# A change to a kernel

A Trainium2 kernel in Tile. Each change is traced through the code before it is run; then its result is given, and at the end why.

## The inputs

The reference program's inputs, by name, type and shape:

~~~text
L0_attn_x: float32 [2, 2048, 256]
L0_attn_Wq: float32 [3, 256, 256]
L0_attn_bq: float32 [3, 256]
L0_attn_Wk: float32 [3, 256, 256]
L0_attn_bk: float32 [3, 256]
L0_attn_Wv: float32 [3, 256, 256]
L0_attn_bv: float32 [3, 256]
L0_attn_Wo: float32 [3, 256, 256]
L0_attn_bo: float32 [3, 256]
L0_attn_omega: float32 [3, 16, 8]
L0_attn_ln1_g: float32 [3, 256]
L0_attn_ln1_b: float32 [3, 256]
L0_attn_ln2_g: float32 [3, 256]
L0_attn_ln2_b: float32 [3, 256]
L0_attn_W1: float32 [3, 256, 1024]
L0_attn_bf1: float32 [3, 1024]
L0_attn_W2: float32 [3, 1024, 256]
L0_attn_bf2: float32 [3, 256]
L0_ffn_wqkv: float32 [2, 256, 1536]
L0_ffn_q_scale: float32 [2, 64]
L0_ffn_k_scale: float32 [2, 64]
L0_ffn_wo: float32 [2, 512, 256]
L0_ffn_ln_g: float32 [2, 256]
L0_ffn_ln_b: float32 [2, 256]
L0_ffn_w1: float32 [2, 256, 1364]
L0_ffn_b1: float32 [2, 1364]
L0_ffn_w2: float32 [2, 682, 256]
L0_ffn_b2: float32 [2, 256]
L0_c: float32 [2, 256]
L0_wmod: float32 [256, 1536]
~~~

## The kernel

This version passes the check below. Parts that the changes do not touch are left out, as marked.

~~~python
from contextlib import ExitStack
import concourse.bass as bass
import concourse.tile as tile
from concourse import mybir
from concourse._compat import with_exitstack
F32 = mybir.dt.float32
AF = mybir.ActivationFunctionType
ALU = mybir.AluOpType
AX = mybir.AxisListType
PSUM = bass.MemoryType.PSUM
P = 128
KT = 2
TB = 512
NCH = TB // P
TA = 256
NCA = TA // P
EPS = 1e-5
C_ID, C_CAUS, C_MEAN, C_NH, C_HM, C_HM2, C_WIN, C_END = 0, 128, 256, 384, 512, 520, 536, 792
V_C = 0
V_A = 4
VA = {"bq": 0, "bk": 2, "bo": 4, "g1": 6, "b1": 8, "g2": 10, "b2": 12, "bf1": 14, "bf2": 22}
VA_N = 24
V_F = V_A + 3 * VA_N
VF = {"lg": 0, "lb": 2, "b1a": 4, "b1g": 10, "b2": 16}
VF_N = 18
V_END = V_F + 2 * VF_N
HID_CH = [128] * 5 + [42]
@with_exitstack
def block_kernel(ctx: ExitStack, tc: tile.TileContext, t: dict, out: bass.AP):
    nc = tc.nc
    x_in = t["x"]
    B, S, D = x_in.shape
    NB = S // TB
    LA = t["Wq"].shape[0]
    DFF = t["W1"].shape[2]
    NF = DFF // P
    LF = t["wqkv"].shape[0]
    INNER = t["wo"].shape[1]
    HID = t["w2"].shape[1]
    NH = 8
    const = ctx.enter_context(tc.tile_pool(name="const", bufs=1))
    xdram = ctx.enter_context(tc.tile_pool(name="xdram", bufs=1, space=bass.MemoryType.DRAM))
    vec = const.tile([P, V_END], F32, name="vec")
    nc.sync.dma_start(vec, t["vecs"])
    cst = const.tile([P, C_END], F32, name="cst")
    nc.sync.dma_start(cst, t["consts"])
    ident = cst[:, C_ID : C_ID + P]
# ... lines 48 to 53 left out
    eps_t = const.tile([P, 1], F32, name="eps_t")
    nc.gpsimd.memset(eps_t, EPS)
    eps_d = const.tile([P, 1], F32, name="eps_d")
    nc.gpsimd.memset(eps_d, 16e-6)
    mhalf = const.tile([P, 16], F32, name="mhalf")
    nc.gpsimd.memset(mhalf, -0.5)
    mod = const.tile([P, 6, KT, B], F32, name="mod")
    omt = const.tile([P, LA, 2, 4, 2, 8], F32, name="omt")
    bvb = const.tile([P, LA, D], F32, name="bvb")
# ... lines 63 to 66 left out
    NROW = R_G0 + 4 * B
    nc.scalar.preload_act_table_set("natural_log_exp_and_others")
    done = set()
    def planned(jobs, at_once):
        jobs, live, held, now, count = iter(jobs), [], {}, 0.0, 0
        while True:
            while len(live) < at_once:
                g = next(jobs, None)
                if g is None:
                    break
                live.append([now, count, g, None, None])
                count += 1
            if not live:
                return
            e = min(
                e[:2] + [e] for e in live
                if held.get(e[3], e) is e and (e[4] is None or e[4] in done)
            )[2]
            if e[3]:
                held[e[3]] = e
            step = next(e[2], None)
            keep = step[2] if step and len(step) > 2 else None
            for k in [k for k, o in held.items() if o is e and k != keep]:
                del held[k]
            if step is None:
                live.remove(e)
                continue
            now = max(now, e[0]) + step[0]
            e[0] = now + step[1]
            e[3:] = list(step[2:]) + [None] * (4 - len(step))
    def woven(chains):
        chains, live, newest = iter(chains), [], None
        coming = next(chains, None)
        while coming or live:
            if coming and (newest is None or newest not in live or newest[1] >= coming[1]):
                newest = [coming[0], 0]
                live.append(newest)
                coming = next(chains, None)
            for e in list(live):
                e[1] += 1
                if next(e[0], live) is live:
                    live.remove(e)
    def parked(name, shape):
        return {
            (b, n): xdram.tile(shape, F32, tag=f"{name}{b}{n}", name=f"{name}{b}{n}")
            for b in range(B)
            for n in range(NB)
        }
    xmid = parked("x", [P, NCH, D])
    hmid = parked("h", [P, KT, TB])
    shared = ctx.enter_context(tc.tile_pool(name="wAF", bufs=1))
    ROOM = 3072
    nt = S // P
    NFH = len(HID_CH)
    def load_attn(l):
        wqkv = shared.tile([P, ROOM], F32, tag="wa0", name="wqkv").rearrange("p (k n) -> p k n", k=KT)
        nc.sync.dma_start(wqkv, t["wqkv"][l].rearrange("(k p) n -> p k n", p=P))
        room = shared.tile([P, ROOM], F32, tag="wb0", name="rsn_wo")
        rsn = room[:, : nt * P].rearrange("p (t i d) -> p t i d", i=2, d=64)
        nc.scalar.dma_start(rsn, t["rope_s"])
        room2 = shared.tile([P, ROOM], F32, tag="wa1", name="rc_qks")
# ... lines 128 to 135 left out
    def scale_tables(rc, rsn, qks):
        for hf in range(2):
            nc.gpsimd.tensor_tensor(
                rsn[:, :, :, 32 * hf : 32 * hf + 32],
                rsn[:, :, :, 32 * hf : 32 * hf + 32],
                qks[:, :, 32 * (1 - hf) : 32 * (1 - hf) + 32].unsqueeze(1).to_broadcast([P, nt, 2, 32]),
                ALU.mult,
            )
        nc.vector.tensor_tensor(rc, rc, qks.unsqueeze(1).to_broadcast([P, nt, 2, 64]), ALU.mult)
    AW, GW = HID_CH[0] * (NFH - 1), HID_CH[-1]
    G_AT = 64
    def load_mlp(l):
        W1W = 2 * AW + G_AT + GW
        w1 = shared.tile([P, ROOM], F32, tag="wb1", name="w1")[:, : KT * W1W].rearrange(
            "p (k n) -> p k n", k=KT
        )
        src = t["w1"][l].rearrange("(k p) n -> p k n", p=P)
        nc.gpsimd.memset(w1[:, :, 2 * AW + GW : 2 * AW + G_AT], 0.0)
        for dst, at, w in (
            (0, 0, AW), (AW, HID, AW), (2 * AW, AW, GW), (2 * AW + G_AT, HID + AW, GW)
        ):
            nc.sync.dma_start(w1[:, :, dst : dst + w], src[:, :, at : at + w])
        return w1
    def load_w2(pool, l):
        w2 = pool.tile([P, NFH, D], F32, tag="w2", name="w2")
        nc.scalar.dma_start(
            w2[:, : NFH - 1, :], t["w2"][l, :AW, :].rearrange("(k p) n -> p k n", p=P)
        )
        nc.scalar.dma_start(w2[:GW, NFH - 1, :], t["w2"][l, AW:, :])
        return w2
    attn_w, mlp_w = {}, {}
    with ExitStack() as c1:
        wp = c1.enter_context(tc.tile_pool(name="wA", bufs=1))
        psum = c1.enter_context(tc.tile_pool(name="psA", bufs=1, space=PSUM))
        brow = wp.tile([P, NROW, D], F32, name="brow")
        hp = c1.enter_context(tc.tile_pool(name="hA", bufs=3))
        work = c1.enter_context(tc.tile_pool(name="workA", bufs=2))
        def load_x(b, n):
            xin = work.tile([P, NCA, D], F32, tag="xin", name="xin", bufs=3)
            nc.sync.dma_start(
                xin, x_in[b, n * TA : (n + 1) * TA, :].rearrange("(c p) d -> p c d", p=P)
            )
            return xin
        def mm_tile(name):
            return psum.tile([P, TB], F32, tag="mm", name=name, bufs=3)
        with tc.tile_pool(name="pro", bufs=1) as pro:
            wmod = pro.tile([P, KT, 6 * D], F32, name="wmod")
# ... lines 183 to 185 left out
            om_rep = pro.tile([P, LA, 8], F32, name="om_rep")
            for h in range(8):
                nc.gpsimd.dma_start(om_rep[16 * h : 16 * h + 16], t["omega"].rearrange("l d m -> d l m"))
            W = {}
            for l in range(LA):
                pool = shared if l < 2 else wp
                wa = pool.tile([P, ROOM], F32, tag=f"wa{l}", name=f"wa{l}")
                wb = pool.tile([P, ROOM], F32, tag=f"wb{l}", name=f"wb{l}")
# ... lines 194 to 207 left out
            sg = pro.tile([P, KT * B], F32, name="sg")
# ... lines 209 to 212 left out
            cols = pro.tile([P, NROW, KT], F32, name="cols")
            def col(i, *parts):
                op = parts[2] if len(parts) > 2 else ALU.add
                if len(parts) == 1:
                    nc.vector.tensor_copy(cols[:, i, :], parts[0])
                else:
                    nc.vector.tensor_tensor(cols[:, i, :], parts[0], parts[1], op)
            def va(l, name):
                o = V_A + l * VA_N + VA[name]
                return vec[:, o : o + KT]
            def spread(lo, hi):
                for i in range(lo, hi, 2):
                    wide = pro.tile([P, 2 * KT, P], F32, tag="wide", name="wide", bufs=2)
# ... lines 226 to 242 left out
            pm = mm_tile("pm")
# ... lines 244 to 255 left out
            for i in (2, 5):
                sgn = pro.tile([P, KT, B], F32, name=f"sgn{i}")
                nc.vector.tensor_scalar(sgn, mod[:, i], 0.0, 2.0, ALU.is_ge, ALU.mult)
                nc.vector.tensor_scalar(sgn, sgn, -1.0, None, ALU.add)
                neg = pro.tile([P, KT, B], F32, name=f"neg{i}")
# ... lines 261 to 287 left out
        rp = c1.enter_context(tc.tile_pool(name="rA", bufs=2))
        fp = c1.enter_context(tc.tile_pool(name="featA", bufs=2))
        sp = c1.enter_context(tc.tile_pool(name="smallA", bufs=2))
        def normed(src):
            mv = sp.tile([P, NCA, 2], F32, tag="mv", name="mv")
            for c in range(NCA):
                bs = sp.tile([P, 6], F32, tag="bs", name="bs")
                nc.vector.bn_stats(bs, src[:, c, :])
                nc.vector.bn_aggr(mv[:, c, :], bs)
            rs = sp.tile([P, NCA], F32, tag="rs", name="rs")
            nc.scalar.activation(rs, mv[:, :, 1], AF.Ln, bias=eps_t)
            nc.scalar.activation(rs, rs, AF.Exp, scale=-0.5)
            dn = work.tile([P, NCA, D], F32, tag="dn", name="dn", bufs=3)
# ... lines 301 to 304 left out
            return dn
        def turned(dn, dst, gain, bias):
            tp = mm_tile("ntp").rearrange("p (k c) -> p k c", k=KT)
            for kt in range(KT):
                for c in range(NCA):
                    nc.tensor.transpose(
                        tp[:, kt, c * P : (c + 1) * P], dn[:, c, kt * P : (kt + 1) * P], ident
                    )
            for kt in range(KT):
                nc.scalar.activation(dst[:, kt, :], tp[:, kt, :], AF.Identity, bias=bias(kt), scale=gain(kt))
        def scaled(dn, gi, bi, plus=None):
            r = work.tile([P, NCA, D], F32, tag="res", name="res", bufs=6)
            add = brow[:, bi, :].unsqueeze(1).to_broadcast([P, NCA, D])
            if plus is not None:
                nc.gpsimd.tensor_tensor(plus, plus, add, ALU.add)
                add = plus
            nc.gpsimd.tensor_tensor(r, dn, brow[:, gi, :].unsqueeze(1).to_broadcast([P, NCA, D]), ALU.mult)
            nc.gpsimd.tensor_tensor(r, r, add, ALU.add)
            return r
        state = {}
        zsum = {}
        zero = rp.tile([P, 1], F32, tag="zero", name="zero", bufs=1)
        nc.gpsimd.memset(zero, 0.0)
        par = rp.tile([P, 2], F32, tag="par", name="par", bufs=1)
        nc.vector.tensor_reduce(par, hmask.rearrange("p (i q) -> p q i", q=2), AX.X, ALU.add)
        vpads = [
            rp.tile([P, NCA, 8, 4, 16], F32, tag=f"vp{i}", name=f"vp{i}", bufs=1) for i in range(2)
# ... lines 332 to 335 left out
        def favor_layer(b, n, l, h, hres):
            va = V_A + l * VA_N
            def v(name, i=0):
                return vec[:, va + VA[name] + i : va + VA[name] + i + 1]
            xs = {}
            for wn, bn in (("Wq", "bq"), ("Wk", "bk")):
                pq = mm_tile("pq").rearrange("p (g c) -> p g c", g=KT)
# ... lines 343 to 351 left out
                xs[wn] = fp.tile([P, 2, KT, TA], F32, tag="xs", name="xs", bufs=2)
# ... lines 353 to 378 left out
            for wn in ("Wq", "Wk"):
# ... lines 380 to 391 left out
                ft = fp.tile([P, KT, TA], F32, tag=f"f{wn}", name="ft", bufs=1)
# ... lines 393 to 395 left out
            qe = sp.tile([P, KT, 2, TA], F32, tag="qe", name="qe", bufs=1)
# ... lines 397 to 399 left out
            z = fp.tile([P, KT, TA], F32, tag="z", name="z", bufs=1)
# ... lines 401 to 410 left out
            zsum[b, l] = sp.tile([P, KT], F32, tag=f"z{b}{l}", name="zl")
# ... lines 412 to 417 left out
            ktm = fp.tile([P, NCA, KT, P], F32, tag="ktm", name="ktm", bufs=1)
            nc.scalar.copy(ktm, tk)
            def scores(c):
                cs = slice(c * P, (c + 1) * P)
                scs = [psum.tile([P, KT, 2, P], F32, tag="sc", name="sc", bufs=4) for _ in range(4)]
# ... lines 423 to 429 left out
                for i in range(4):
                    am = sp.tile([P, 2 * KT, P], F32, tag="att", name="att", bufs=8)
# ... lines 432 to 450 left out
            sm = sp.tile([P, NCA, KT, P], F32, tag="sum", name="sum", bufs=1)
# ... lines 452 to 460 left out
            else:
                half = sp.tile([P, KT, P], F32, tag="stm", name="sth")
# ... lines 463 to 469 left out
            rb = fp.tile([P, KT, TA], F32, tag="rb", name="rb", bufs=1)
# ... lines 471 to 473 left out
            nd = mm_tile("nd").rearrange("p (g c) -> p g c", g=KT)
            def from_states(c, first):
                for g in range(KT):
                    nc.tensor.matmul(
                        nd[:, g, c * P : (c + 1) * P],
                        states[c][:, g, :],
                        qf[:, g, c * P : (c + 1) * P],
                        start=first and g == 0,
                        stop=False,
                        skip_group_check=True,
                    )
            def from_values(c, first):
                for g in range(KT):
                    for q in range(2):
# ... lines 488 to 506 left out
            if old is None:
                state[b, l] = sp.tile([P, KT, P], F32, tag=f"st{b}{l}", name="st", bufs=1)
            nc.gpsimd.tensor_tensor(state[b, l], states[1], sm[:, 1], ALU.add)
            aT = fp.tile([P, KT, TA], F32, tag="aT", name="aT", bufs=1)
            nc.vector.tensor_tensor(aT, nd, rb, ALU.mult)
            yield 3.0, 1.2
            s = work.tile([P, NCA, D], F32, tag="s", name="s1")
            po = mm_tile("po").rearrange("p (c d) -> p c d", c=NCA)
# ... lines 515 to 527 left out
            h1 = hp.tile([P, KT, TA], F32, tag="h1", name="h1", bufs=3)
# ... lines 529 to 531 left out
            acc = psum.tile([P, NCA, D], F32, tag="acc", name="acc", bufs=1)
            fr = {}
            for f in range(NF + 1):
                if f < NF:
                    pf = psum.tile([P, TA], F32, tag="sc", name="pf", bufs=4)
# ... lines 537 to 544 left out
                    fr[f] = fp.tile([P, TA], F32, tag="fr", name="fr", bufs=3)
# ... lines 546 to 558 left out
            s = work.tile([P, NCA, D], F32, tag="s", name="s2")
# ... lines 560 to 565 left out
            h2 = hp.tile([P, KT, TA], F32, tag="h", name="h2")
# ... lines 567 to 570 left out
        def next_weights():
            late.append(0)
            if len(late) == B:
                attn_w[0] = load_attn(0)
                mlp_w[0] = load_mlp(0)
            elif len(late) == 2 * B:
                scale_tables(*attn_w[0][1:4])
        late = []
        def favor_block(b, n):
            dn = normed(early.pop(b) if n == 0 else load_x(b, n))
            yield 0.0, 4.0
            h = hp.tile([P, KT, TA], F32, tag="h", name="h0")
# ... lines 583 to 591 left out
            x1 = scaled(h, R_GE + b, R_BE + b, load_x(b, n))
            at = n * NCA % NCH
            blk = b, n * TA // TB
            nc.sync.dma_start(xmid[blk][:, at : at + NCA, :], x1)
            dn = normed(x1)
            yield 0.0, 7.0
            hm = hp.tile([P, KT, TA], F32, tag="hm", name="hm", bufs=1)
            turned(dn, hm, lambda k: mod[:, 4, k, b : b + 1], lambda k: mod[:, 3, k, b : b + 1])
            nc.sync.dma_start(hmid[blk][:, :, at * P : at * P + TA], hm)
            yield 0.5, 0.0
        with tc.manual_schedule(engines={mybir.EngineType.PE}):
            planned([favor_block(b, n) for n in range(S // TA) for b in range(B)], 4)
    with ExitStack() as c2:
        strm = c2.enter_context(tc.tile_pool(name="strm", bufs=2 * B * NB))
        wp = c2.enter_context(tc.tile_pool(name="wF", bufs=1))
        work = c2.enter_context(tc.tile_pool(name="workF", bufs=8))
        ap_ = c2.enter_context(tc.tile_pool(name="attF", bufs=2))
        psum = c2.enter_context(tc.tile_pool(name="psF", bufs=1, space=PSUM))
        def mm2(name):
            return psum.tile([P, TB], F32, tag="mm", name=name, bufs=2)
        def new_stream(b, n, before):
            s = strm.tile([P, 2 * TB + 1], F32, tag="s", name=f"s_{b}_{n}")
            if before is None:
                nc.gpsimd.memset(s[:, TB : TB + 1], 0.0)
            else:
                nc.gpsimd.tensor_copy(s[:, TB : TB + 1], before[:, 2 * TB : 2 * TB + 1])
            return s
        def rows(s):
            return [s[:, :TB], s[:, TB + 1 :]]
        entry = {}
        for b in range(B):
            for n in range(NB):
                s = new_stream(b, n, entry.get((b, n - 1)))
                for kt in range(KT):
                    nc.sync.dma_start(rows(s)[kt], hmid[b, n][:, kt, :])
                entry[b, n] = s
        win_r = wp.tile([P, 2 * P], F32, name="win_r")
        for i in range(2):
            nc.gpsimd.tensor_copy(win_r[:, i * P : (i + 1) * P], win[:, (1 - i) * P : (2 - i) * P])
        w2s = {0: load_w2(wp, 0)}
        streams = [entry, {}]
        mids = [{}, {}]
        keys, vals = {}, {}
        def v(l, name, i=0, rows_=P):
            o = V_F + l * VF_N + VF[name] + i
            return vec[:rows_, o : o + 1]
        def attn_tile(l, b, n, c):
            cur, mid = streams[l], mids[l]
            wqkv, rc, rsn, _, wo = attn_w[l]
            if l > 0 and (b, n, c) == (0, 1, 0):
                mlp_w[l] = load_mlp(l)
                w2s[l] = load_w2(wp, l)
            s = cur[b, n]
            ti = n * NCH + c
            qk = work.tile([P, 2, NH, 64], F32, tag="w4", name="qk")
            vt = ap_.tile([P, INNER], F32, tag="v", name="vt", bufs=5)
            def project(i):
                pq = mm2("pqkv")
                for kt in range(KT):
                    nc.tensor.matmul(
                        pq,
                        s[:, kt * TB + c * P : kt * TB + (c + 1) * P],
                        wqkv[:, kt, i * INNER : (i + 1) * INNER],
                        start=(kt == 0),
                        stop=(kt == KT - 1),
                    )
                nc.scalar.copy(vt if i == 2 else qk[:, i].rearrange("p h d -> p (h d)"), pq)
            project(0)
            yield
            project(1)
            rot = work.tile([P, 2, NH, 64], F32, tag="w4", name="rot")
            for hf in range(2):
                lo, hi = 32 * hf, 32 * (1 - hf)
                nc.gpsimd.tensor_tensor(
                    rot[:, :, :, lo : lo + 32],
                    qk[:, :, :, hi : hi + 32],
                    rsn[:, ti, :, lo : lo + 32].unsqueeze(2).to_broadcast([P, 2, NH, 32]),
                    ALU.mult,
                )
            sq = work.tile([P, 2 * NH, 64], F32, tag="w4", name="sq")
            nc.scalar.activation(sq, qk.rearrange("p i h d -> p (i h) d"), AF.Square)
            ss = ap_.tile([P, 2 * NH], F32, tag="ss", name="ss")
            nc.vector.tensor_reduce(ss, sq, AX.X, ALU.add)
            nc.vector.tensor_scalar(ss, ss, 1e-24, None, ALU.max)
            nc.gpsimd.tensor_tensor(ss, ss, mhalf, ALU.pow)
            yield
            project(2)
            nc.vector.tensor_tensor(
                qk, qk, rc[:, ti].unsqueeze(2).to_broadcast([P, 2, NH, 64]), ALU.mult
            )
            nc.gpsimd.tensor_tensor(qk, qk, rot, ALU.add)
            yield
            qk3 = qk.rearrange("p i h d -> p (i h) d")
            nc.vector.tensor_tensor(qk3, qk3, ss.unsqueeze(2).to_broadcast([P, 2 * NH, 64]), ALU.mult)
            yield
            yield
            if ti == 0:
                keys[l, b] = ap_.tile([P, NH // 2, 4, P], F32, tag="kT", name="kT", bufs=1)
            kT = keys[l, b]
            qT = ap_.tile([P, NH // 2, P], F32, tag="qT", name="qT")
            for i in range(2):
                tp = psum.tile([P, NH // 2, P], F32, tag="tr", name="tp", bufs=3)
                flat = qk[:, i].rearrange("p h d -> p (h d)")
                for pr in range(NH // 2):
                    nc.tensor.transpose(tp[:, pr, :], flat[:, pr * P : (pr + 1) * P], ident)
                if i == 0:
                    nc.scalar.copy(qT, tp)
                else:
                    nc.vector.tensor_copy(kT[:, :, ti % 4, :], tp)
            vals[l, b, ti] = vt
            nj = 1 if ti == 0 else 2
            kw = nj * P
            at = ti % 4
            if nj == 1:
                around, slots, wm = [ti], slice(0, 1), win[:, P:]
            elif at == 0:
                around, slots, wm = [ti, ti - 1], slice(0, 4, 3), win_r
            else:
                around, slots, wm = [ti - 1, ti], slice(at - 1, at + 1), win
            yield
            if l > 0 and (b, ti) == (0, 0):
                nc.scalar.preload_act_table_set("natural_log_exp_and_others")
            mx = ap_.tile([P, NH], F32, tag="mx", name="mx")
            sm = ap_.tile([P, NH], F32, tag="sum", name="sum")
            probs = []
            for hg in range(2):
                pm = work.tile([P, 4, kw], F32, tag="w4", name="pm")
                probs.append(pm)
                sp_ = psum.tile([P, 2, TB], F32, tag="sim", name="sim", bufs=1)
                for pp in range(2):
                    pr = 2 * hg + pp
                    for par in range(2):
                        rs_ = slice(64 * par, 64 * par + 64)
                        nc.tensor.matmul(
                            sp_[:, par, pp * 256 : pp * 256 + kw],
                            qT[rs_, pr, :],
                            kT[rs_, pr, slots, :],
                            start=True,
                            stop=True,
                        )
                for pp in range(2):
                    for par in range(2):
                        hd = 4 * hg + 2 * pp + par
                        nc.vector.tensor_tensor_reduce(
                            pm[:, hd - 4 * hg, :],
                            sp_[:, par, pp * 256 : pp * 256 + kw],
                            wm,
                            1.0,
                            -3e38,
                            ALU.add,
                            ALU.max,
                            mx[:, hd : hd + 1],
                        )
                h4 = slice(4 * hg, 4 * hg + 4)
                nc.vector.tensor_scalar(mx[:, h4], mx[:, h4], -1.0, None, ALU.mult)
                for hd in range(4 * hg, 4 * hg + 4):
                    nc.scalar.activation(
                        pm[:, hd - 4 * hg, :],
                        pm[:, hd - 4 * hg, :],
                        AF.Exp,
                        bias=mx[:, hd : hd + 1],
                        accum_out=sm[:, hd : hd + 1],
                    )
                yield
            def turned(pr):
                tp = psum.tile([P, 2, nj, P], F32, tag="tr", name="ptp", bufs=3)
                for u in range(2):
                    for j in range(nj):
                        nc.tensor.transpose(
                            tp[:, u, j, :],
                            probs[pr // 2][:, 2 * (pr % 2) + u, j * P : (j + 1) * P],
                            ident,
                        )
                pT = ap_.tile([P, 2, nj, P], F32, tag="pT", name="pT", bufs=4)
                if pr % 2:
                    nc.vector.tensor_copy(pT, tp)
                else:
                    nc.scalar.copy(pT, tp)
                return pT
            av = psum.tile([P, NH // 2, P], F32, tag="av", name="av", bufs=1)
            def weigh(pr, pT):
                for j in range(nj):
                    for u in range(2):
                        hd = 2 * pr + u
                        nc.tensor.matmul(
                            av[64 * u : 64 * u + 64, pr, :],
                            vals[l, b, around[j]][:, hd * 64 : (hd + 1) * 64],
                            pT[:, u, j, :],
                            start=(j == 0),
                            stop=(j == nj - 1),
                            skip_group_check=True,
                        )
            pT = [turned(0), turned(1)]
            yield
            for pr in range(2):
                weigh(pr, pT[pr])
            pT = [turned(2), turned(3)]
            nc.vector.reciprocal(sm, sm)
            rr = ap_.tile([P, NH, 64], F32, tag="rr", name="rr", bufs=1)
            nc.gpsimd.tensor_copy(rr, sm.unsqueeze(2).to_broadcast([P, NH, 64]))
            yield
            for pr in range(2, 4):
                weigh(pr, pT[pr - 2])
            rt = psum.tile([P, NH // 2, P], F32, tag="tr", name="rt", bufs=3)
            for k in range(NH // 2):
                nc.tensor.transpose(
                    rt[:, k, :], rr[:, 2 * k : 2 * k + 2, :].rearrange("p h d -> p (h d)"), ident
                )
            rb = ap_.tile([P, NH // 2, P], F32, tag="rb", name="rb", bufs=1)
            nc.scalar.copy(rb, rt)
            oT = ap_.tile([P, NH // 2, P], F32, tag="oT", name="oT")
            nc.vector.tensor_tensor(oT, av, rb, ALU.mult)
            yield
            yield
            po = mm2("po2")[:, : KT * P].rearrange("p (m c) -> p m c", m=KT)
            for m in range(KT):
                for k in range(INNER // P):
                    nc.tensor.matmul(
                        po[:, m, :],
                        wo[:, k, m * P : (m + 1) * P],
                        oT[:, k, :],
                        start=(k == 0),
                        stop=(k == INNER // P - 1),
# ... lines 815 to 817 left out
            y = mid[b, n]
            cs = slice(c * P, (c + 1) * P)
            for m in range(KT):
                nc.vector.tensor_tensor(rows(y)[m][:, cs], po[:, m, :], rows(s)[m][:, cs], ALU.add)
            yield
            src = y[:, : 2 * TB].rearrange("p (k c) -> p k c", k=KT)[:, :, cs]
            def mean_of(a, name):
                both = ap_.tile([P, P], F32, tag="both", name="both")
                nc.gpsimd.tensor_tensor(both, a[:, 0, :], a[:, 1, :], ALU.add)
                m = mm2(name)[:, :P]
                nc.tensor.matmul(m, mean_w, both, start=True, stop=True)
                return m
            mean = mean_of(src, "mean")
            yield
            d = ap_.tile([P, KT, P], F32, tag="ln_d", name="ln_d")
            nc.vector.tensor_tensor(d, src, mean.unsqueeze(1).to_broadcast([P, KT, P]), ALU.subtract)
            sq2 = ap_.tile([P, KT, P], F32, tag="ln_sq", name="ln_sq")
            nc.scalar.activation(sq2, d, AF.Square)
            yield
            var = mean_of(sq2, "var")
            yield
            rs = ap_.tile([P, P], F32, tag="rs", name="ln_rs")
            nc.scalar.activation(rs, var, AF.Ln, bias=eps_t)
            nc.scalar.activation(rs, rs, AF.Exp, scale=-0.5)
            nc.vector.tensor_tensor(d, d, rs.unsqueeze(1).to_broadcast([P, KT, P]), ALU.mult)
            for kt in range(KT):
                nc.scalar.activation(
                    s[:, kt * TB + c * P : kt * TB + (c + 1) * P],
                    d[:, kt, :],
                    AF.Identity,
                    bias=v(l, "lb", kt),
                    scale=v(l, "lg", kt),
                )
        def finish_block(l, b, n, acc):
            y = mids[l][b, n]
            last = l == LF - 1
            if not last:
                nxt = streams[l + 1]
                z = new_stream(b, n, nxt.get((b, n - 1)))
                zr = rows(z)
                nxt[b, n] = z
            else:
                z = work.tile([P, KT, TB], F32, tag="w4", name="z")
                zr = [z[:, 0, :], z[:, 1, :]]
            for m in range(KT):
                nc.vector.scalar_tensor_tensor(
                    zr[m], acc[:, m, :], v(l, "b2", m), rows(y)[m], ALU.add, ALU.add
                )
            if last:
                xt = work.tile([P, NCH, D], F32, tag="w4", name="xl")
                nc.sync.dma_start(xt, xmid[b, n])
                for m in range(KT):
                    nc.scalar.activation(zr[m], zr[m], AF.Identity, scale=mod[:, 5, m, b : b + 1])
                return zr, xt
        def write_block(b, n, zr, xt):
            res = work.tile([P, NCH, D], F32, tag="w4", name="res")
            for c2_ in range(NCH // 2):
                tp = psum.tile([P, 2, D], F32, tag="tr", name="ztp", bufs=3)
                for u in range(2):
                    c = 2 * c2_ + u
                    for m in range(KT):
                        nc.tensor.transpose(
                            tp[:, u, m * P : (m + 1) * P], zr[m][:, c * P : (c + 1) * P], ident
                        )
                half = slice(2 * c2_, 2 * c2_ + 2)
                nc.vector.tensor_tensor(res[:, half, :], tp, xt[:, half, :], ALU.add)
            nc.sync.dma_start(
                out[b, n * TB : (n + 1) * TB, :].rearrange("(c p) d -> p c d", p=P), res
            )
        def mlp(l):
            w1, w2 = mlp_w[l], w2s[l]
            tiles = [(b, n, f) for b in range(B) for n in range(NB) for f in range(NFH)]
            ge, ready = {}, None
            for i, (b, n, f) in enumerate(tiles):
                if l + 1 < LF and i == NFH:
                    attn_w[l + 1] = load_attn(l + 1)
                if l + 1 < LF and i == 3 * NFH:
                    scale_tables(*attn_w[l + 1][1:4])
                hb, w = streams[l][b, n], HID_CH[f]
                pg = psum.tile([P, TB], F32, tag="tr", name="pg", bufs=3)
                if f < NFH - 1:
                    pa = mm2("pa")
                    parts = ((pg, AW + f * P, P), (pa, f * P, P))
                    gate = pg
                else:
                    pa = pg
                    parts = ((pg, 2 * AW, G_AT + GW),)
                    gate = pg[G_AT : G_AT + w, :]
                for pt, off, m in parts:
                    for kt in range(KT):
                        nc.tensor.matmul(
                            pt[:m, :],
                            w1[:, kt, off : off + m],
                            hb[:, kt * TB : (kt + 1) * TB],
                            start=(kt == 0),
                            stop=(kt == KT - 1),
                        )
                ge[i] = ap_.tile([P, TB], F32, tag="pT", name="ge", bufs=4)
                nc.scalar.activation(ge[i][:w, :], gate, AF.Gelu, bias=v(l, "b1g", f, w))
                nc.vector.scalar_tensor_tensor(
                    ge[i][:w, :], pa[:w, :], v(l, "b1a", f, w), ge[i][:w, :], ALU.add, ALU.mult
                )
                if ready:
                    write_block(*ready)
                    ready = None
                if i > 0:
                    ready = second(l, i - 1, tiles[i - 1], ge.pop(i - 1), w2)
                yield
            ready = second(l, len(tiles) - 1, tiles[-1], ge.pop(len(tiles) - 1), w2)
            if ready:
                yield
                write_block(*ready)
        accs = [None]
        def second(l, i, tile_, g, w2):
            b, n, f = tile_
            w = HID_CH[f]
            if f == 0:
                accs[0] = psum.tile([P, KT, TB], F32, tag="sim", name="acc", bufs=1)
            acc = accs[0]
            for m in range(KT):
                nc.tensor.matmul(
                    acc[:, m, :],
                    w2[:w, f, m * P : (m + 1) * P],
                    g[:w, :],
                    start=(f == 0),
                    stop=(f == NFH - 1),
                )
            if f == NFH - 1:
                done = finish_block(l, b, n, acc)
                return done and (b, n, *done)
        chains = []
        for l in range(LF):
            for b in range(B):
                for n in range(NB):
                    for c in range(NCH):
                        first = l > 0 and (b, n, c) == (0, 0, 0)
                        chains.append((attn_tile(l, b, n, c), 46 if first else 4))
            chains.append((mlp(l), 11))
        woven(chains)
_PLAIN = {
# ... lines 958 to 998 left out
    scale = np.power(base[None, :], power[:, None])
    scale = np.concatenate([scale, scale], -1)
# ... lines 1001 to 1003 left out
        qk = np.stack([v * scale * f(8.0), v / scale], 1).astype(f)
# ... lines 1005 to 1009 left out
    def put(col, a, width=P):
        for k in range(0, len(a), width):
            part = a[k : k + width]
            v[: len(part), col + k // width] = part
    c = inp["L0_c"]
    for kt in range(KT):
# ... lines 1016 to 1022 left out
        for n, src in names.items():
# ... lines 1024 to 1034 left out
def kernel(**inputs):
# ... lines 1036 to 1044 left out
    args = {
        k: nc.dram_tensor(f"in_{k}_dram", a.shape, mybir.dt.from_np(a.dtype), kind="ExternalInput").ap()
# ... lines 1047 to 1049 left out
    out = nc.dram_tensor("out_0_dram", shape, F32, kind="ExternalOutput").ap()
# ... lines 1051 to 1055 left out
~~~

## The check

Each version is built for the chip and then run in the instruction-level simulator with its race detector on. The run must end, and the outputs must be finite and agree with the reference within bounds. A version can fail by a data race, a semaphore race, a deadlock, NaN or inf, wrong values, a read of memory that it has not written, or a refusal by the build. The simulator fills memory that was never written with NaN and refuses most reads of bytes that still belong to an earlier tile. Tile gives a tile its slot at its first write; tiles of one tag take their slots in the order in which the code first writes them, while other ready work may be reordered; a deadlock over slots is found when the kernel is built.

## Change 1, to the kernel above

~~~diff
--- before.py
+++ after.py
@@ -94,18 +94,8 @@
             now = max(now, e[0]) + step[0]
             e[0] = now + step[1]
             e[3:] = list(step[2:]) + [None] * (4 - len(step))
-    def woven(chains):
-        chains, live, newest = iter(chains), [], None
-        coming = next(chains, None)
-        while coming or live:
-            if coming and (newest is None or newest not in live or newest[1] >= coming[1]):
-                newest = [coming[0], 0]
-                live.append(newest)
-                coming = next(chains, None)
-            for e in list(live):
-                e[1] += 1
-                if next(e[0], live) is live:
-                    live.remove(e)
+    STEPS = [0.0, 0.09, 0.22, 1.07, 1.12, 1.22, 2.11, 2.21, 3.04, 3.08, 3.10, 3.28]
+    FEED = 0.33
     def parked(name, shape):
         return {
             (b, n): xdram.tile(shape, F32, tag=f"{name}{b}{n}", name=f"{name}{b}{n}")
@@ -607,17 +597,17 @@
         work = c2.enter_context(tc.tile_pool(name="workF", bufs=8))
         ap_ = c2.enter_context(tc.tile_pool(name="attF", bufs=2))
         psum = c2.enter_context(tc.tile_pool(name="psF", bufs=1, space=PSUM))
-        def mm2(name):
-            return psum.tile([P, TB], F32, tag="mm", name=name, bufs=2)
+        def bank(name):
+            return psum.tile([P, TB], F32, tag="ps", name=name, bufs=8)
         def new_stream(b, n, before):
-            s = strm.tile([P, 2 * TB + 1], F32, tag="s", name=f"s_{b}_{n}")
+            s = strm.tile([P, 2 * TB + 2], F32, tag="s", name=f"s_{b}_{n}")
             if before is None:
                 nc.gpsimd.memset(s[:, TB : TB + 1], 0.0)
             else:
                 nc.gpsimd.tensor_copy(s[:, TB : TB + 1], before[:, 2 * TB : 2 * TB + 1])
             return s
         def rows(s):
-            return [s[:, :TB], s[:, TB + 1 :]]
+            return [s[:, :TB], s[:, TB + 1 : 2 * TB + 1]]
         entry = {}
         for b in range(B):
             for n in range(NB):
@@ -631,7 +621,8 @@
         w2s = {0: load_w2(wp, 0)}
         streams = [entry, {}]
         mids = [{}, {}]
-        keys, vals = {}, {}
+        vals = {}
+        kT = ap_.tile([P, NH // 2, 4, P], F32, name="kT", bufs=1)
         def v(l, name, i=0, rows_=P):
             o = V_F + l * VF_N + VF[name] + i
             return vec[:rows_, o : o + 1]
@@ -646,7 +637,7 @@
             qk = work.tile([P, 2, NH, 64], F32, tag="w4", name="qk")
             vt = ap_.tile([P, INNER], F32, tag="v", name="vt", bufs=5)
             def project(i):
-                pq = mm2("pqkv")
+                pq = bank("pqkv")
                 for kt in range(KT):
                     nc.tensor.matmul(
                         pq,
@@ -670,27 +661,24 @@
                 )
             sq = work.tile([P, 2 * NH, 64], F32, tag="w4", name="sq")
             nc.scalar.activation(sq, qk.rearrange("p i h d -> p (i h) d"), AF.Square)
-            ss = ap_.tile([P, 2 * NH], F32, tag="ss", name="ss")
+            ss = ap_.tile([P, 2 * NH], F32, tag="ss", name="ss", bufs=3)
             nc.vector.tensor_reduce(ss, sq, AX.X, ALU.add)
             nc.vector.tensor_scalar(ss, ss, 1e-24, None, ALU.max)
-            nc.gpsimd.tensor_tensor(ss, ss, mhalf, ALU.pow)
+            nc.scalar.activation(ss, ss, AF.Ln)
+            nc.scalar.activation(ss, ss, AF.Exp, scale=-0.5)
             yield
             project(2)
             nc.vector.tensor_tensor(
                 qk, qk, rc[:, ti].unsqueeze(2).to_broadcast([P, 2, NH, 64]), ALU.mult
             )
             nc.gpsimd.tensor_tensor(qk, qk, rot, ALU.add)
+            nc.vector.tensor_tensor(
+                qk[:, 1], qk[:, 1], ss[:, NH:].unsqueeze(2).to_broadcast([P, NH, 64]), ALU.mult
+            )
             yield
-            qk3 = qk.rearrange("p i h d -> p (i h) d")
-            nc.vector.tensor_tensor(qk3, qk3, ss.unsqueeze(2).to_broadcast([P, 2 * NH, 64]), ALU.mult)
-            yield
-            yield
-            if ti == 0:
-                keys[l, b] = ap_.tile([P, NH // 2, 4, P], F32, tag="kT", name="kT", bufs=1)
-            kT = keys[l, b]
             qT = ap_.tile([P, NH // 2, P], F32, tag="qT", name="qT")
             for i in range(2):
-                tp = psum.tile([P, NH // 2, P], F32, tag="tr", name="tp", bufs=3)
+                tp = bank("tp").rearrange("p (k c) -> p k c", c=P)
                 flat = qk[:, i].rearrange("p h d -> p (h d)")
                 for pr in range(NH // 2):
                     nc.tensor.transpose(tp[:, pr, :], flat[:, pr * P : (pr + 1) * P], ident)
@@ -717,13 +705,13 @@
             for hg in range(2):
                 pm = work.tile([P, 4, kw], F32, tag="w4", name="pm")
                 probs.append(pm)
-                sp_ = psum.tile([P, 2, TB], F32, tag="sim", name="sim", bufs=1)
+                sp_ = [bank("sim") for _ in range(2)]
                 for pp in range(2):
                     pr = 2 * hg + pp
                     for par in range(2):
                         rs_ = slice(64 * par, 64 * par + 64)
                         nc.tensor.matmul(
-                            sp_[:, par, pp * 256 : pp * 256 + kw],
+                            sp_[par][:, pp * 256 : pp * 256 + kw],
                             qT[rs_, pr, :],
                             kT[rs_, pr, slots, :],
                             start=True,
@@ -734,7 +722,7 @@
                         hd = 4 * hg + 2 * pp + par
                         nc.vector.tensor_tensor_reduce(
                             pm[:, hd - 4 * hg, :],
-                            sp_[:, par, pp * 256 : pp * 256 + kw],
+                            sp_[par][:, pp * 256 : pp * 256 + kw],
                             wm,
                             1.0,
                             -3e38,
@@ -743,18 +731,25 @@
                             mx[:, hd : hd + 1],
                         )
                 h4 = slice(4 * hg, 4 * hg + 4)
-                nc.vector.tensor_scalar(mx[:, h4], mx[:, h4], -1.0, None, ALU.mult)
+                nc.vector.scalar_tensor_tensor(
+                    mx[:, h4], mx[:, h4], -1.0, ss[:, h4], ALU.mult, ALU.mult
+                )
                 for hd in range(4 * hg, 4 * hg + 4):
                     nc.scalar.activation(
                         pm[:, hd - 4 * hg, :],
                         pm[:, hd - 4 * hg, :],
                         AF.Exp,
                         bias=mx[:, hd : hd + 1],
+                        scale=ss[:, hd : hd + 1],
                         accum_out=sm[:, hd : hd + 1],
                     )
+                nc.vector.reciprocal(sm[:, h4], sm[:, h4])
+                nc.gpsimd.tensor_tensor(
+                    pm, pm, sm[:, h4].unsqueeze(2).to_broadcast([P, 4, kw]), ALU.mult
+                )
                 yield
             def turned(pr):
-                tp = psum.tile([P, 2, nj, P], F32, tag="tr", name="ptp", bufs=3)
+                tp = bank("ptp")[:, : 2 * nj * P].rearrange("p (u j c) -> p u j c", u=2, j=nj)
                 for u in range(2):
                     for j in range(nj):
                         nc.tensor.transpose(
@@ -768,8 +763,7 @@
                 else:
                     nc.scalar.copy(pT, tp)
                 return pT
-            av = psum.tile([P, NH // 2, P], F32, tag="av", name="av", bufs=1)
-            def weigh(pr, pT):
+            def weigh(av, pr, pT):
                 for j in range(nj):
                     for u in range(2):
                         hd = 2 * pr + u
@@ -781,29 +775,17 @@
                             stop=(j == nj - 1),
                             skip_group_check=True,
                         )
-            pT = [turned(0), turned(1)]
+            pT = []
+            for hg in range(2):
+                pT += [turned(2 * hg), turned(2 * hg + 1)]
+                yield
+            av = bank("av").rearrange("p (k c) -> p k c", c=P)
+            for pr in range(NH // 2):
+                weigh(av, pr, pT[pr])
+            oT = ap_.tile([P, NH // 2, P], F32, tag="oT", name="oT")
+            nc.vector.tensor_copy(oT, av)
             yield
-            for pr in range(2):
-                weigh(pr, pT[pr])
-            pT = [turned(2), turned(3)]
-            nc.vector.reciprocal(sm, sm)
-            rr = ap_.tile([P, NH, 64], F32, tag="rr", name="rr", bufs=1)
-            nc.gpsimd.tensor_copy(rr, sm.unsqueeze(2).to_broadcast([P, NH, 64]))
-            yield
-            for pr in range(2, 4):
-                weigh(pr, pT[pr - 2])
-            rt = psum.tile([P, NH // 2, P], F32, tag="tr", name="rt", bufs=3)
-            for k in range(NH // 2):
-                nc.tensor.transpose(
-                    rt[:, k, :], rr[:, 2 * k : 2 * k + 2, :].rearrange("p h d -> p (h d)"), ident
-                )
-            rb = ap_.tile([P, NH // 2, P], F32, tag="rb", name="rb", bufs=1)
-            nc.scalar.copy(rb, rt)
-            oT = ap_.tile([P, NH // 2, P], F32, tag="oT", name="oT")
-            nc.vector.tensor_tensor(oT, av, rb, ALU.mult)
-            yield
-            yield
-            po = mm2("po2")[:, : KT * P].rearrange("p (m c) -> p m c", m=KT)
+            po = bank("po2")[:, : KT * P].rearrange("p (m c) -> p m c", m=KT)
             for m in range(KT):
                 for k in range(INNER // P):
                     nc.tensor.matmul(
@@ -817,37 +799,34 @@
                 mid[b, n] = new_stream(b, n, mid.get((b, n - 1)))
             y = mid[b, n]
             cs = slice(c * P, (c + 1) * P)
-            for m in range(KT):
-                nc.vector.tensor_tensor(rows(y)[m][:, cs], po[:, m, :], rows(s)[m][:, cs], ALU.add)
-            yield
-            src = y[:, : 2 * TB].rearrange("p (k c) -> p k c", k=KT)[:, :, cs]
+            plain = [a.rearrange("p (k c) -> p k c", k=KT)[:, :, cs] for a in (y, s)]
+            nc.vector.tensor_tensor(plain[0], po, plain[1], ALU.add)
+            src, normed_ = [
+                a[:, : 2 * TB].rearrange("p (k c) -> p k c", k=KT)[:, :, cs] for a in (y, s)
+            ]
             def mean_of(a, name):
                 both = ap_.tile([P, P], F32, tag="both", name="both")
                 nc.gpsimd.tensor_tensor(both, a[:, 0, :], a[:, 1, :], ALU.add)
-                m = mm2(name)[:, :P]
+                yield
+                m = bank(name)[:, :P]
                 nc.tensor.matmul(m, mean_w, both, start=True, stop=True)
                 return m
-            mean = mean_of(src, "mean")
-            yield
+            mean = yield from mean_of(src, "mean")
             d = ap_.tile([P, KT, P], F32, tag="ln_d", name="ln_d")
             nc.vector.tensor_tensor(d, src, mean.unsqueeze(1).to_broadcast([P, KT, P]), ALU.subtract)
             sq2 = ap_.tile([P, KT, P], F32, tag="ln_sq", name="ln_sq")
             nc.scalar.activation(sq2, d, AF.Square)
-            yield
-            var = mean_of(sq2, "var")
-            yield
+            var = yield from mean_of(sq2, "var")
             rs = ap_.tile([P, P], F32, tag="rs", name="ln_rs")
             nc.scalar.activation(rs, var, AF.Ln, bias=eps_t)
             nc.scalar.activation(rs, rs, AF.Exp, scale=-0.5)
-            nc.vector.tensor_tensor(d, d, rs.unsqueeze(1).to_broadcast([P, KT, P]), ALU.mult)
-            for kt in range(KT):
-                nc.scalar.activation(
-                    s[:, kt * TB + c * P : kt * TB + (c + 1) * P],
-                    d[:, kt, :],
-                    AF.Identity,
-                    bias=v(l, "lb", kt),
-                    scale=v(l, "lg", kt),
-                )
+            nc.vector.tensor_tensor(normed_, d, rs.unsqueeze(1).to_broadcast([P, KT, P]), ALU.mult)
+            if c == NCH - 1:
+                for kt in range(KT):
+                    h = s[:, kt * TB : (kt + 1) * TB]
+                    nc.scalar.activation(
+                        h, h, AF.Identity, bias=v(l, "lb", kt), scale=v(l, "lg", kt)
+                    )
         def finish_block(l, b, n, acc):
             y = mids[l][b, n]
             last = l == LF - 1
@@ -861,7 +840,7 @@
                 zr = [z[:, 0, :], z[:, 1, :]]
             for m in range(KT):
                 nc.vector.scalar_tensor_tensor(
-                    zr[m], acc[:, m, :], v(l, "b2", m), rows(y)[m], ALU.add, ALU.add
+                    zr[m], acc[m], v(l, "b2", m), rows(y)[m], ALU.add, ALU.add
                 )
             if last:
                 xt = work.tile([P, NCH, D], F32, tag="w4", name="xl")
@@ -872,7 +851,7 @@
         def write_block(b, n, zr, xt):
             res = work.tile([P, NCH, D], F32, tag="w4", name="res")
             for c2_ in range(NCH // 2):
-                tp = psum.tile([P, 2, D], F32, tag="tr", name="ztp", bufs=3)
+                tp = bank("ztp").rearrange("p (u d) -> p u d", u=2)
                 for u in range(2):
                     c = 2 * c2_ + u
                     for m in range(KT):
@@ -894,9 +873,9 @@
                 if l + 1 < LF and i == 3 * NFH:
                     scale_tables(*attn_w[l + 1][1:4])
                 hb, w = streams[l][b, n], HID_CH[f]
-                pg = psum.tile([P, TB], F32, tag="tr", name="pg", bufs=3)
+                pg = bank("pg")
                 if f < NFH - 1:
-                    pa = mm2("pa")
+                    pa = bank("pa")
                     parts = ((pg, AW + f * P, P), (pa, f * P, P))
                     gate = pg
                 else:
@@ -912,7 +891,7 @@
                             start=(kt == 0),
                             stop=(kt == KT - 1),
                         )
-                ge[i] = ap_.tile([P, TB], F32, tag="pT", name="ge", bufs=4)
+                ge[i] = ap_.tile([P, TB], F32, tag="ge", name="ge", bufs=3)
                 nc.scalar.activation(ge[i][:w, :], gate, AF.Gelu, bias=v(l, "b1g", f, w))
                 nc.vector.scalar_tensor_tensor(
                     ge[i][:w, :], pa[:w, :], v(l, "b1a", f, w), ge[i][:w, :], ALU.add, ALU.mult
@@ -932,11 +911,11 @@
             b, n, f = tile_
             w = HID_CH[f]
             if f == 0:
-                accs[0] = psum.tile([P, KT, TB], F32, tag="sim", name="acc", bufs=1)
+                accs[0] = [bank("acc") for _ in range(KT)]
             acc = accs[0]
             for m in range(KT):
                 nc.tensor.matmul(
-                    acc[:, m, :],
+                    acc[m],
                     w2[:w, f, m * P : (m + 1) * P],
                     g[:w, :],
                     start=(f == 0),
@@ -945,15 +924,20 @@
             if f == NFH - 1:
                 done = finish_block(l, b, n, acc)
                 return done and (b, n, *done)
-        chains = []
+        steps, start = [], 0.0
+        NT, NM = B * nt, B * NB * NFH
         for l in range(LF):
-            for b in range(B):
-                for n in range(NB):
-                    for c in range(NCH):
-                        first = l > 0 and (b, n, c) == (0, 0, 0)
-                        chains.append((attn_tile(l, b, n, c), 46 if first else 4))
-            chains.append((mlp(l), 11))
-        woven(chains)
+            tiles = [attn_tile(l, b, n, c) for b in range(B) for n in range(NB) for c in range(NCH)]
+            steps += [(start + i + at, l, i, g) for i, g in enumerate(tiles) for at in STEPS]
+            at, g = start + NT, mlp(l)
+            ramps = [0.5, 1.3, 1.8, 2.2, 2.6, 3.0]
+            whens = [at + w for w in ramps]
+            whens += [whens[-1] + FEED * (i + 1) for i in range(NM - len(ramps))]
+            steps += [(w, l, NT, g) for w in whens] + [(whens[-1] + FEED, l, NT, g)]
+            start = whens[-1] - 1.0
+        with tc.manual_schedule(engines={mybir.EngineType.PE}):
+            for *_, g in sorted(steps, key=lambda e: e[:3]):
+                next(g, None)
 _PLAIN = {
     "x": "L0_attn_x",
     "Wq": "L0_attn_Wq",
~~~

### Trace

1. The diff, in order.
   - `woven` goes; the constants `STEPS` (12 entries) and `FEED = 0.33` come.
   - PSUM: `mm2` and the tags "mm", "tr", "sim", "av" become `bank`, with one tag "ps", `bufs=8`, `[P, 512]` F32.
   - `new_stream` tiles go from 1025 to 1026 columns; `rows` gets an explicit end.
   - `keys` goes; one `kT` is shared by all layers and batches.
   - `ss` gets `bufs=3`, and its power moves from gpsimd to Ln and Exp on scalar. Only the key half of `qk` is scaled; the query factor enters through `scale=ss` and `mx`.
   - Scores use two separate banks. `pm` is normalised on gpsimd; `rr`, `rt` and `rb` go.
   - The turned tiles, `av` and `oT` are rearranged. `mean_of` becomes a sub-generator.
   - The residual add is one instruction over `plain`. The affine runs once per block at `c == NCH - 1`.
   - `ge` gets its own tag with `bufs=3`; `acc` becomes two banks.
   - The driver is a sorted list of `next` calls under a manual PE schedule.

2. PSUM size and holding. A bank is 512 × 4 = 2048 bytes, and eight of them fill the 8 banks per partition that the Trainium skill's PSUM page gives. Could PE wait for a bank that only a later PE instruction frees? `pq`, `tp`, `sp_`, `ptp`, `av`, `po`, `mean`, `var`, `pg` and `pa` are all consumed in the segment that writes them. Only `acc` (2 banks) lives across segments. Consumers of `pg` need a `ge` slot: `ge[i]` needs `ge[i-3]`, which is read by `second(i-3)` during trip i-2, earlier in code order. No cycle here.

3. `attn_tile` segments, counted by yields: project 0; project 1; project 2; transposes; hg 0; hg 1; turned 0-1; turned 2-3; `av`; `po` up to the yield in `mean_of`; `mean` up to the second such yield; `var` to the end. That is 12 segments for 12 `STEPS`, so every attention tile is exhausted.

4. Slots across tiles, with tile t at times t + `STEPS`.
   - "w4": at t+0.09, `qk` of t, `rot`, `sq` and the two `pm` of t-2 are live: 5 of 8. `pm` 0 of t-2 ends at t+0.11, before the new one at t+0.12.
   - "v": `vt` of t-4 is last read at t+0.04, before the write at t+0.22, so four are live of 5.
   - "pT": tile t-1 reads its four at t+2.04, before t's first at t+2.11.
   - "ss" lives from 0.09 to 1.22, so two of 3. These all fit.

5. `kT` shared. Could a new batch overwrite keys still wanted? Tile t writes slot `ti % 4` at t+1.07. Tile t-1 has issued its score matmuls by t+0.22, earlier in the code, so Tile's tracking orders the write after them. At ti = 0 only slot 0 is read; at ti = 4, `slice(0, 4, 3)` reads slots 0 and 3, both of the same batch. Correct.

6. Stream layout. 1026 = 2 × 513, so `plain` covers columns 0-511 and 513-1024, matching `rows`. `src` and `normed_` use 512-wide halves, the shifted layout that the old writes to `s` also used. Tile c's residual read reaches column 512+128(c+1), which tile c+1 overwrites only in its segment 12, later. Column 1025 is never read. The affine at c = 3 covers columns 0-1023 after all four tiles wrote them, and before the MLP reads. Column 512 of `y` comes from `new_stream`. This closes.

7. Arithmetic. The score is ss_q·(q·k + wm), with the bias -ss_q·max, so the softmax is the same where `win` holds zeros and a large negative mask. The mask values are in left-out lines. `ss` is at least 1e-24 before Ln, so it is finite. In `pm * sm`, both gpsimd operands are SBUF. `po` is the only PSUM input of the residual add. `weigh` opens and closes one group per quadrant pair before the next `start` there; the PSUM page's bank × quadrant clearing is respected.

8. SBUF. `ge` adds 3 × 2048 = 6144 bytes, `rr` and `rb` return 4096, `ss` adds 64. The net is about 2.1 KB. The total depends on B and NB and is not formed here.

9. Layer handover. `start = whens[-1] - 1.0`: layer 1 begins on block 0, whose `finish_block` came much earlier. `load_attn(l + 1)` at i = 6 is traced at NT+3.33, after the last attention segment at NT-1+3.28 = NT+2.28. `mids[1]` begins at start+3.08, after layer 0's last `finish_block` at start+1.33, so half of the stream slots are free.

10. Calls to `mlp(l)`. `whens` holds 6 ramps plus NM-6 further times, which is NM; the list adds one more `(whens[-1] + FEED, l, NT, g)`, so there are NM+1 calls. The generator's loop has NM trips, each ending in `yield`: call 1 runs i = 0, call NM runs i = NM-1. Call NM+1 leaves the loop and runs
    `ready = second(l, len(tiles) - 1, ...)`.
    Does it finish there? In layer 0 `finish_block` returns None, `ready` is falsy, and the generator ends. In the last layer it returns `zr, xt`, so `ready` is `(b, n, zr, xt)`, and
    `if ready: yield` suspends.
    `write_block(*ready)` stands behind that yield and needs call NM+2.

11. Is there another caller? The driver is `for *_, g in sorted(steps, ...): next(g, None)`, and nothing drains the generators afterwards. The removed `woven` kept every chain live until `next` returned its sentinel. Earlier blocks are written at the trip after their `second` (block 0: `second` at i = 6, write at i = 7). Only the final block, (B-1, NB-1), has its write behind the extra yield.

12. Consequence. `write_block` holds the only printed `dma_start` into `out`. For b = B-1 and the last 512 rows no DMA is traced. Nothing in the instruction stream waits for it, so the run ends normally. Those rows of `out` are never written, and the simulator's fill leaves them NaN; no instruction reads them, so there is no refused read on the way.

13. Weighing. The slot, bank, ring and layout suspicions closed. The missing NM+2nd call is certain on every schedule and does not depend on left-out lines: the last output block stays unwritten. The forecast is a build that succeeds, a run that ends, and NaN in the last 512 rows of the last batch. A zero-filled output would instead make it wrong values, which the stated fill makes less likely.

Verdict before the run: it produces NaN or inf (chance of passing: 3 in 100).

### Result

The version produced NaN or inf.

~~~text
output 0 (2, 2048, 256): relative error nan (under 2e-2 is asked for); farthest at (1, 1536, 0): nan for -0.33100423216819763; 131072 of 1048576 elements are not finite
~~~

## Trying a fix

Steps 10 to 12 found this: 131072 non-finite elements are 512 rows of 256 columns, and batch 1 from row 1536 is the block whose `write_block` stands behind the last `yield` of `mlp(1)`. One more `next` per `mlp` generator supplies it; in layer 0 the default of `next` absorbs it.

~~~diff
--- before.py
+++ after.py
@@ -934,5 +934,6 @@
             whens = [at + w for w in ramps]
             whens += [whens[-1] + FEED * (i + 1) for i in range(NM - len(ramps))]
-            steps += [(w, l, NT, g) for w in whens] + [(whens[-1] + FEED, l, NT, g)]
+            steps += [(w, l, NT, g) for w in whens]
+            steps += [(whens[-1] + FEED * (i + 1), l, NT, g) for i in range(2)]
             start = whens[-1] - 1.0
         with tc.manual_schedule(engines={mybir.EngineType.PE}):
~~~

Call NM+2 resumes the last generator after its `yield` and traces `write_block`, so the missing rows get their DMA. In layer 0 the generator is already exhausted and `next(g, None)` does nothing. The write needs one "w4" tile and two banks at the very end, when every attention tile is finished. All other blocks held finite values, since only 131072 elements were bad; a finite but wrong value elsewhere is the remaining risk. Chance of passing: 93 in 100.

The patched version passed the check.

The run confirms the missing call: with it the check passes, on the simulator, as the patched version was not run on a chip. The patch cures the fault, since the last store is now traced, and gives up neither an overlap nor a part of the change. Draining `mlp(l)` after the sorted list, or dropping the `yield` under the final `if ready:`, were other places to mend.

## Why change 1 failed

The deciding rule is Python's: a generator's body after a `yield` runs only on a further `next`, and an instruction in a body that is not run is never traced. Before the change, `woven` called `next` on each chain until it was exhausted. A chip would be harmed too: the program holds no DMA into those rows, so they would keep whatever the memory held, not necessarily NaN (not run).

The trace in hindsight. The forecast before the first run was right, and steps 10 to 12 decided it.

Step 7 rested on left-out mask values. The pass gives no sign against that reading.

To carry over. When a loop that exhausts generators is replaced by a fixed list of `next` calls, either drain each generator after the list, or count its yields on its longest path, conditional yields after the loop included, and check that the last call reaches the last instruction that the result needs.
